# FFN input path: split the normalised rows into fp16 high and low parts first, then transpose both with DMA instead of TensorE

A Trainium2 kernel in raw Bass, reviewed for correctness before it was run.

## The reference

~~~python
import numpy as np
import jax
import jax.numpy as jnp
def _softmax(x, axis=-1):
    return jax.nn.softmax(x, axis=axis)
def _gelu(x):
    return jax.nn.gelu(x, approximate=True)
def _silu(x):
    return jax.nn.silu(x)
def _sigmoid(x):
    return jax.nn.sigmoid(x)
def _layernorm(x, axis=-1, eps=1e-05):
    m = jnp.mean(x, axis=axis, keepdims=True)
    v = jnp.var(x, axis=axis, keepdims=True)
    return (x - m) / jnp.sqrt(v + eps)
def _scatter_add(tgt, idx, src, axis=0):
    return tgt.at[idx].add(src)
def _segment_sum(src, seg, n):
    return jax.ops.segment_sum(src, seg, n)
kernel_name = 'mk_pixart_resid_d1_seqx_r4_dd5409'
def setup_inputs(seed: int=0):
    np.random.seed(seed)
    _w = jnp.asarray
    def _rec_inputs():
        import jax
        import jax.numpy as jnp
        _rk = jax.random.key(seed)
        x = -0.003379 + 0.9984 * jax.random.normal(jax.random.fold_in(_rk, 1), (8, 256, 256), jnp.float32)
        _lenS = 256 - jax.random.randint(jax.random.fold_in(_rk, 7), (8,), 0, max(1, 256 // 4) + 1, jnp.int32)
        _lenS2 = 256 - jax.random.randint(jax.random.fold_in(_rk, 8), (8,), 0, max(1, 256 // 4) + 1, jnp.int32)
        cond_1024 = -0.0142567 + 1.00875 * jax.random.normal(jax.random.fold_in(_rk, 11), (8, 256), jnp.float32)
        _ctx_1024P = jax.random.normal(jax.random.fold_in(_rk, 12), (8, 16, 256), jnp.float32)
        _ctx_1024c = jax.random.dirichlet(jax.random.fold_in(_rk, 512), 0.3 * jnp.ones((16,), jnp.float32), (8, 256))
        _ctx_1024t = jnp.einsum('bsk,bkd->bsd', _ctx_1024c, _ctx_1024P)
        _ctx_1024t = _ctx_1024t * jax.lax.rsqrt(jnp.mean(jnp.square(_ctx_1024t)) + 1e-12) * 0.953939
        ctx_1024 = -5.72187e-05 + 0.999849 * (_ctx_1024t + 0.3 * jax.random.normal(jax.random.fold_in(_rk, 612), (8, 256, 256), jnp.float32))
        return (x, cond_1024, ctx_1024)
    x, cond_1024, ctx_1024 = _rec_inputs()
    def _L0_xcond_setup():
        import jax, jax.numpy as jnp
        import numpy as np
        B, N, K, D, T = (16, 1024, 16, 256, 3)
        EPS_ATTN = 1e-08
        LN_EPS = 1e-05
        def _ln(x, g, b):
            mu = jnp.mean(x, axis=-1, keepdims=True)
            var = jnp.mean(jnp.square(x - mu), axis=-1, keepdims=True)
            return (x - mu) * jax.lax.rsqrt(var + LN_EPS) * g + b
        key = jax.random.key(seed)
        ks = jax.random.split(key, 16)
        w = lambda k, i, o: jax.random.normal(k, (i, o), jnp.float32) * 0.02
        inp = {'x_cls': jax.random.normal(ks[0], (B, D), jnp.float32), 'x': jax.random.normal(ks[1], (B, N, D), jnp.float32), 'noise': jax.random.normal(ks[2], (B, K, D), jnp.float32), 'q_mu': jax.random.normal(ks[3], (1, 1, D), jnp.float32), 'q_logsig': jax.random.normal(ks[4], (1, 1, D), jnp.float32) * 0.02, 'lnkv_g': jnp.ones((D,), jnp.float32), 'lnkv_b': jnp.zeros((D,), jnp.float32), 'lnq_g': jnp.ones((D,), jnp.float32), 'lnq_b': jnp.zeros((D,), jnp.float32), 'lnm_g': jnp.ones((D,), jnp.float32), 'lnm_b': jnp.zeros((D,), jnp.float32), 'lnp_g': jnp.ones((D,), jnp.float32), 'lnp_b': jnp.zeros((D,), jnp.float32), 'wk': w(ks[5], D, D), 'bk': jnp.zeros((D,), jnp.float32), 'wv': w(ks[6], D, D), 'bv': jnp.zeros((D,), jnp.float32), 'wq': w(ks[7], D, D), 'bq': jnp.zeros((D,), jnp.float32), 'wu': w(ks[8], D, D), 'bu': jnp.zeros((D,), jnp.float32), 'w1': w(ks[9], D, D), 'b1': jnp.zeros((D,), jnp.float32), 'w2': w(ks[10], D, D), 'b2': jnp.zeros((D,), jnp.float32)}
        return inp
    _L0_xcond_all = _L0_xcond_setup()
    _L0_xcond_in = {k: v for k, v in _L0_xcond_all.items() if k in ('q_mu', 'q_logsig', 'lnkv_g', 'lnkv_b', 'lnq_g', 'lnq_b', 'lnm_g', 'lnm_b', 'lnp_g', 'lnp_b', 'wk', 'bk', 'wv', 'bv', 'wq', 'bq', 'wu', 'bu', 'w1', 'b1', 'w2', 'b2')}
    del _L0_xcond_all
    def _L0_ffn_setup():
        import jax, jax.numpy as jnp
        import numpy as np
        EPS = 1e-06
        LN_EPS = 1e-05
        def _absmean_core(W):
            gamma = jnp.mean(jnp.abs(W)) + EPS
            Ws = W / gamma
            Wq = jnp.sign(Ws) * jnp.minimum(jnp.round(jnp.abs(Ws)), 1.0)
            return (Wq, gamma)
        @jax.custom_vjp
        def absmean(W):
            return _absmean_core(W)[0]
        def _absmean_fwd(W):
            Wq, gamma = _absmean_core(W)
            return (Wq, gamma)
        def _absmean_bwd(gamma, g):
            return (g / gamma,)
        absmean.defvjp(_absmean_fwd, _absmean_bwd)
        def layernorm(x, w, b, eps=LN_EPS):
            mu = jnp.mean(x, axis=-1, keepdims=True)
            var = jnp.mean((x - mu) ** 2, axis=-1, keepdims=True)
            return (x - mu) * jax.lax.rsqrt(var + eps) * w + b
        key = jax.random.key(seed)
        k1, k2, k3 = jax.random.split(key, 3)
        d, h = (256, 1024)
        B, T = (8, 512)
        return {'x': jax.random.normal(k1, (B, T, d), jnp.float32), 'W_fc': jax.random.normal(k2, (h, d), jnp.float32), 'ln_w': jnp.ones((h,), jnp.float32), 'ln_b': jnp.zeros((h,), jnp.float32), 'W_proj': jax.random.normal(k3, (d, h), jnp.float32)}
    _L0_ffn_all = _L0_ffn_setup()
    _L0_ffn_in = {k: v for k, v in _L0_ffn_all.items() if k in ('W_fc', 'ln_w', 'ln_b', 'W_proj')}
    del _L0_ffn_all
    return {'x': x, 'cond_1024': cond_1024, 'ctx_1024': ctx_1024, 'L0_xcond_q_mu': _L0_xcond_in['q_mu'], 'L0_xcond_q_logsig': _L0_xcond_in['q_logsig'], 'L0_xcond_lnkv_g': _L0_xcond_in['lnkv_g'], 'L0_xcond_lnkv_b': _L0_xcond_in['lnkv_b'], 'L0_xcond_lnq_g': _L0_xcond_in['lnq_g'], 'L0_xcond_lnq_b': _L0_xcond_in['lnq_b'], 'L0_xcond_lnm_g': _L0_xcond_in['lnm_g'], 'L0_xcond_lnm_b': _L0_xcond_in['lnm_b'], 'L0_xcond_lnp_g': _L0_xcond_in['lnp_g'], 'L0_xcond_lnp_b': _L0_xcond_in['lnp_b'], 'L0_xcond_wk': _L0_xcond_in['wk'], 'L0_xcond_bk': _L0_xcond_in['bk'], 'L0_xcond_wv': _L0_xcond_in['wv'], 'L0_xcond_bv': _L0_xcond_in['bv'], 'L0_xcond_wq': _L0_xcond_in['wq'], 'L0_xcond_bq': _L0_xcond_in['bq'], 'L0_xcond_wu': _L0_xcond_in['wu'], 'L0_xcond_bu': _L0_xcond_in['bu'], 'L0_xcond_w1': _L0_xcond_in['w1'], 'L0_xcond_b1': _L0_xcond_in['b1'], 'L0_xcond_w2': _L0_xcond_in['w2'], 'L0_xcond_b2': _L0_xcond_in['b2'], 'L0_ffn_W_fc': _L0_ffn_in['W_fc'], 'L0_ffn_ln_w': _L0_ffn_in['ln_w'], 'L0_ffn_ln_b': _L0_ffn_in['ln_b'], 'L0_ffn_W_proj': _L0_ffn_in['W_proj']}
def reference(x, cond_1024, ctx_1024, L0_xcond_q_mu, L0_xcond_q_logsig, L0_xcond_lnkv_g, L0_xcond_lnkv_b, L0_xcond_lnq_g, L0_xcond_lnq_b, L0_xcond_lnm_g, L0_xcond_lnm_b, L0_xcond_lnp_g, L0_xcond_lnp_b, L0_xcond_wk, L0_xcond_bk, L0_xcond_wv, L0_xcond_bv, L0_xcond_wq, L0_xcond_bq, L0_xcond_wu, L0_xcond_bu, L0_xcond_w1, L0_xcond_b1, L0_xcond_w2, L0_xcond_b2, L0_ffn_W_fc, L0_ffn_ln_w, L0_ffn_ln_b, L0_ffn_W_proj):
    import jax
    import jax.numpy as jnp
    def _L0_xcond_ref(x_cls, x, noise, q_mu, q_logsig, lnkv_g, lnkv_b, lnq_g, lnq_b, lnm_g, lnm_b, lnp_g, lnp_b, wk, bk, wv, bv, wq, bq, wu, bu, w1, b1, w2, b2):
        import jax, jax.numpy as jnp
        import numpy as np
        B, N, K, D, T = (16, 1024, 16, 256, 3)
        EPS_ATTN = 1e-08
        LN_EPS = 1e-05
        def _ln(x, g, b):
            mu = jnp.mean(x, axis=-1, keepdims=True)
            var = jnp.mean(jnp.square(x - mu), axis=-1, keepdims=True)
            return (x - mu) * jax.lax.rsqrt(var + LN_EPS) * g + b
        scale = D ** (-0.5)
        x_in = _ln(x, lnkv_g, lnkv_b)
        k = x_in @ wk + bk
        v = x_in @ wv + bv
        slots = q_mu + jnp.exp(q_logsig) * noise
        for _ in range(T):
            prev = slots
            q = _ln(slots, lnq_g, lnq_b) @ wq + bq
            logits = jnp.einsum('bnd,bkd->bnk', k, q) / scale
            attn = jax.nn.softmax(logits, axis=-1) + EPS_ATTN
            attn = attn / jnp.sum(attn, axis=1, keepdims=True)
            upd = jnp.einsum('bnk,bnd->bkd', attn, v)
            slots = upd @ wu + bu + prev
            h = _ln(slots, lnm_g, lnm_b) @ w1 + b1
            slots = jax.nn.gelu(h, approximate=False) @ w2 + b2 + slots
            slots = _ln(slots + x_cls[:, None, :], lnp_g, lnp_b)
        return slots
    def _L0_ffn_ref(x, W_fc, ln_w, ln_b, W_proj):
        import jax, jax.numpy as jnp
        import numpy as np
        EPS = 1e-06
        LN_EPS = 1e-05
        def _absmean_core(W):
            gamma = jnp.mean(jnp.abs(W)) + EPS
            Ws = W / gamma
            Wq = jnp.sign(Ws) * jnp.minimum(jnp.round(jnp.abs(Ws)), 1.0)
            return (Wq, gamma)
        @jax.custom_vjp
        def absmean(W):
            return _absmean_core(W)[0]
        def _absmean_fwd(W):
            Wq, gamma = _absmean_core(W)
            return (Wq, gamma)
        def _absmean_bwd(gamma, g):
            return (g / gamma,)
        absmean.defvjp(_absmean_fwd, _absmean_bwd)
        def layernorm(x, w, b, eps=LN_EPS):
            mu = jnp.mean(x, axis=-1, keepdims=True)
            var = jnp.mean((x - mu) ** 2, axis=-1, keepdims=True)
            return (x - mu) * jax.lax.rsqrt(var + eps) * w + b
        h = jnp.einsum('btd,hd->bth', x, absmean(W_fc))
        h = jax.nn.gelu(h, approximate=False)
        h = layernorm(h, ln_w, ln_b)
        return jnp.einsum('bth,dh->btd', h, absmean(W_proj))
    x = x + _L0_xcond_ref(cond_1024, ctx_1024, _layernorm(x, axis=-1), L0_xcond_q_mu, L0_xcond_q_logsig, L0_xcond_lnkv_g, L0_xcond_lnkv_b, L0_xcond_lnq_g, L0_xcond_lnq_b, L0_xcond_lnm_g, L0_xcond_lnm_b, L0_xcond_lnp_g, L0_xcond_lnp_b, L0_xcond_wk, L0_xcond_bk, L0_xcond_wv, L0_xcond_bv, L0_xcond_wq, L0_xcond_bq, L0_xcond_wu, L0_xcond_bu, L0_xcond_w1, L0_xcond_b1, L0_xcond_w2, L0_xcond_b2)
    x = x + _L0_ffn_ref(_layernorm(x, axis=-1), L0_ffn_W_fc, L0_ffn_ln_w, L0_ffn_ln_b, L0_ffn_W_proj)
    return x
_drawn_inputs = setup_inputs
def setup_inputs(seed=0):
    import zlib
    import numpy as np
    out = dict(_drawn_inputs(seed))
    spreads = {'L0_xcond_lnkv_g': (1.0, 0.6),
     'L0_xcond_lnkv_b': (0.0, 0.729),
     'L0_xcond_lnq_g': (1.0, 0.6),
     'L0_xcond_lnq_b': (0.0, 0.8),
     'L0_xcond_lnm_g': (1.0, 0.6),
     'L0_xcond_lnm_b': (0.0, 0.8),
     'L0_xcond_lnp_g': (1.0, 0.2),
     'L0_xcond_lnp_b': (0.0, 0.1),
     'L0_xcond_bk': (0.0, 0.337),
     'L0_xcond_bv': (0.0, 0.321),
     'L0_xcond_bq': (0.0, 0.8),
     'L0_xcond_bu': (0.0, 0.1),
     'L0_xcond_b1': (0.0, 0.621),
     'L0_xcond_b2': (0.0, 0.1),
     'L0_ffn_ln_w': (1.0, 0.2),
     'L0_ffn_ln_b': (0.0, 0.1)}
    factors = {'L0_xcond_q_logsig': 8.0}
    for name, (base, spread) in spreads.items():
        noise = np.random.default_rng([zlib.crc32(name.encode()), seed]).standard_normal(out[name].shape)
        drawn = base * np.exp(spread * noise) if base else spread * noise
        out[name] = jnp.asarray(drawn.astype(out[name].dtype))
    for name, factor in factors.items():
        out[name] = (out[name] * factor).astype(out[name].dtype)
    return out
~~~

## The kernel before

This version passed the check below.

Parts that the change does not touch are left out, as marked.

~~~python
from contextlib import ExitStack
import concourse.bass as bass
from concourse import mybir
F32 = mybir.dt.float32
F16 = mybir.dt.float16
ALU = mybir.AluOpType
ACT = mybir.ActivationFunctionType
AX = mybir.AxisListType
B, N, K, D, H = 8, 256, 256, 256, 1024
ROUNDS = 3
P = 128
C2 = D // P
J2 = N // P
HT = H // P
HALF = 512
LOGIT_SCALE = float(D) ** 0.5
EPS_ATTN = 1e-8
LN_EPS = 1e-5
EPS_TERNARY = 1e-6
STEPS = 2 * B
LEAD = 7
WARM_UP = 11
SUM_STEP = 5
CHUNK = 2 * H * D // P // (ROUNDS - 1) // B
RING = 2
COL = {name: C2 * i for i, name in enumerate(
    ["lnkv_g", "lnkv_b", "lnq_g", "lnm_g", "lnm_b", "bk", "bv", "b1"])}
COL_LNB = C2 * len(COL)
NCOL = COL_LNB + HT
ROW = {name: D * i for i, name in enumerate(["bu", "q_mu", "q_logsig", "lnp_g", "lnp_b", "b2"])}
ROWS_EARLY = 3 * D
ROW_LNW = D * len(ROW)
ROW_COND = ROW_LNW + H
NROW = ROW_COND + B * D
def build(nc, x, ctx_in, w_nat, w_tr, w_fc_t, w_proj_t, cols, rows, out):
    with ExitStack() as stack:
        def sb(name, shape, dt=F32):
            return stack.enter_context(nc.sbuf_tensor(name, [P] + shape, dt))
        def sem(name):
            return stack.enter_context(nc.semaphore(name))
        ps_t = [stack.enter_context(nc.psum_tensor(f"ps_t{i}", [P, HALF], F32)) for i in range(2)]
        ps_mid = [stack.enter_context(nc.psum_tensor(f"ps_mid{i}", [P, HALF], F32)) for i in range(2)]
        ps_low = [stack.enter_context(nc.psum_tensor(f"ps_low{i}", [P, 2, HALF], F32)) for i in range(2)]
        X = sb("X", [B, J2, D])
        S = sb("S", [B, J2, D])
        Y = sb("Y", [B, J2, D])
        XH = sb("XH", [B, J2, D])
        KT = sb("KT", [B, C2, N])
        V = sb("V", [B, J2, D + 2])
        XT = sb("XT", [2, C2, K])
        PR = sb("PR", [4, J2, K])
        GT = sb("GT", [4, C2, K])
# ... lines 53 to 65 left out
        bcol = sb("bcol", [C2, P])
        lnbh = sb("lnbh", [HT], F16)
        lnbl = sb("lnbl", [HT], F16)
        lnb_row = sb("lnb_row", [D])
        ckv = sb("ckv", [4, 1])
# ... lines 71 to 78 left out
        cinv = sb("cinv", [B, J2, 1])
        mhalf = sb("mhalf", [J2])
        cond_row = rowv[:, ROW_COND:].rearrange("p (b d) -> p b d", b=B)
        def row(name):
            return rowv[:, ROW[name]:ROW[name] + D]
        def col(name, c):
            return colv[:, COL[name] + c:COL[name] + c + 1]
        WK, WV, WU, W1, W2 = range(5)
        TK, TQ, TV = range(3)
        W1g = wt[:, TK]
        WfT = w3[:, 0:C2 * H].rearrange("p (c h) -> p c h", c=C2)
        WpT = w3[:, C2 * H:].rearrange("p (t d) -> p t d", t=HT)
        Gf = KT[:, :, :, :].rearrange("p b c n -> p (b c n)")[:, 0:2 * H].rearrange("p (r h) -> p r h", r=2)
        GC = KT[:, :, :, :].rearrange("p b c n -> p (b c n)")[:, 2 * H:4 * H].rearrange("p (r h) -> p r h", r=2)
        XR = PR[:, 0:2]
        vf = V[:, :, :, :].rearrange("p b j d -> p (b j d)")
        def halves(at, n):
            return vf[:, at:at + n // 2].bitcast(F16)
        gsum = sb("gsum", [2, 2])
        qsum = sb("qsum", [2, 2])
        gneg = sb("gneg", [2])
        grstd = sb("grstd", [2, 3])
        XTh = halves(0, 2 * C2 * N).rearrange("p (u c k) -> p u c k", u=2, c=C2)
        XTl = halves(C2 * N, 2 * C2 * N).rearrange("p (u c k) -> p u c k", u=2, c=C2)
        GTh = halves(2 * C2 * N, 2 * HT * P).rearrange("p (r t k) -> p r t k", r=2, t=HT)
        GTl = halves(2 * C2 * N + HT * P, 2 * HT * P).rearrange("p (r t k) -> p r t k", r=2, t=HT)
        class Norm:
            def __init__(self, name, slots=B, tiles=J2, applied=None):
                self.tiles = tiles
                self.slots = slots
                self.applied = applied
                self.st = sb(f"{name}_st", [slots, tiles, 2, 6])
                self.mv = sb(f"{name}_mv", [slots, tiles, 2])
                self.ve = sb(f"{name}_ve", [slots, tiles])
                self.nm = sb(f"{name}_nm", [slots, tiles])
                self.ab = sb(f"{name}_ab", [slots, 2, tiles])
                self.stats_done = sem(f"{name}_stats_done")
                self.moments = sem(f"{name}_moments")
                self.chain = sem(f"{name}_chain")
# ... lines 118 to 127 left out
        ffn_in = sem("ffn_in")
        stored = sem("stored")
        consts = sem("consts")
        c_ready = sem("c_ready")
# ... lines 132 to 137 left out
        xm_ready = sem("xm_ready")
        xf_ready = sem("xf_ready")
        x_scaled = sem("x_scaled")
        x_unit = sem("x_unit")
# ... lines 142 to 146 left out
        s_shifted = sem("s_shifted")
        t_ready = sem("t_ready")
        t_copied = sem("t_copied")
        mid_ready = sem("mid_ready")
        mid_read = sem("mid_read")
        low_ready = sem("low_ready")
        low_read = sem("low_read")
        max_ready = sem("max_ready")
        rinv_ready = sem("rinv_ready")
        attn_ready = sem("attn_ready")
        cinv_ready = sem("cinv_ready")
        mag_ready = sem("mag_ready")
        thr_ready = sem("thr_ready")
        below_ready = sem("below_ready")
        tern_ready = sem("tern_ready")
        lnb_parts = sem("lnb_parts")
        lnb_prod = sem("lnb_prod")
        lnb_copied = sem("lnb_copied")
        x1_ready = sem("x1_ready")
        x1_shifted = sem("x1_shifted")
        xth_ready = sem("xth_ready")
        xtl_ready = sem("xtl_ready")
        f1_ready = sem("f1_ready")
        gelu_done = sem("gelu_done")
        gneg_ready = sem("gneg_ready")
        sq_done = sem("sq_done")
        g_chain = sem("g_chain")
        grstd_ready = sem("grstd_ready")
        gc_done = sem("gc_done")
        tg_ready = sem("tg_ready")
        gth_ready = sem("gth_ready")
        gtl_ready = sem("gtl_ready")
        o_ready = sem("o_ready")
        o_done = sem("o_done")
        dve_held, pool_held = sem("dve_held"), sem("pool_held")
        class Norm:
            def __init__(self, name, slots, used, per_item, base=0):
# ... lines 184 to 195 left out
        lnc, lnx = Norm("lnc", 2, xc_ready, 1), Norm("lnx", 2, x_unit, 1)
        lni, lnf = Norm("lni", 2, xq_ready, 1, RING), Norm("lnf", 2, xf_ready, 2)
        lnq, lnm, lnp = (Norm(n, B, None, 0) for n in ("lnq", "lnm", "lnp"))
        x_v = x.rearrange("b (p j) d -> b p (j d)", j=J2)
        c_v = ctx_in.rearrange("b (p j) d -> b p (j d)", j=J2)
        o_v = out.rearrange("b (p j) d -> b p (j d)", j=J2)
        def flat(t, b):
            return t[:, b].rearrange("p j d -> p (j d)")
        def early(n):
            return isinstance(n, int) and n < 2
        def pairs(eng, step, start=0, lo=1, hi=B // 2 - 1):
            for b in range(start, 2 * lo):
                step(b, b % 2, b, None)
            with eng.Fori(lo, hi) as i:
                for u in range(2):
                    step(2 * i + u, u, None, None)
            for b in range(2 * hi, B):
                step(b, b % 2, None, b)
        def in_rounds(eng, step):
            for s in range(LEAD):
                step(0, s, False)
            with eng.Fori(0, ROUNDS - 1) as t:
                for s in range(LEAD, STEPS + LEAD):
                    step(t, s, False)
            for s in range(LEAD, STEPS + LEAD):
                step(ROUNDS - 1, s, True)
        def item(t, s, lag, last):
            i = s - lag
            if i < 0 or (last and i >= STEPS):
                return None
            return t + (i // STEPS), (i // B) % 2, i % B
        def ring(t, half, b):
            return t * STEPS + (B + half * B + b)
        T_FFN = B + ROUNDS * STEPS
        FFN_STEP = STEPS + 1
        def bn_rows(dve, ln, at, tiles):
            dve.sem_inc(dve_held, 1)
            for j in range(J2):
                dve.bn_stats(ln.st[:, at, j], tiles[:, j]).then_inc(ln.stats_done, 1)
        def bn_sum(dve, ln, n, at):
            if ln.slots == 2 and not early(n):
                dve.wait_ge(ln.coef, n + (ln.base - 1))
            dve.wait_ge(ln.stats_done, J2 * n + J2)
            dve.sem_inc(dve_held, 1)
            for j in range(J2):
                dve.bn_aggr(ln.mv[:, at, j], ln.st[:, at, j]).then_inc(ln.moments, 1)
        def ln_coef(pool, ln, n, at, shift=True):
            if ln.slots == 2 and not early(n):
                pool.wait_ge(ln.used, n * ln.per_item + (ln.base - ln.per_item))
# ... lines 245 to 247 left out
            if not shift:
                pool.wait_ge(ln.chain, n + 1)
                pool.tensor_tensor(ln.ab[:, at, 0], ln.ve[:, at], mhalf[:], ALU.pow).then_inc(ln.coef, 1)
                return
            pool.tensor_scalar(ln.nm[:, at], ln.mv[:, at, :, 0], -1.0, None, ALU.mult).then_inc(ln.chain, 1)
            pool.wait_ge(ln.chain, n * 3 + 2)
            pool.tensor_tensor(ln.ab[:, at, 0], ln.ve[:, at], mhalf[:], ALU.pow).then_inc(ln.chain, 1)
            pool.wait_ge(ln.chain, n * 3 + 3)
            pool.tensor_tensor(ln.ab[:, at, 1], ln.nm[:, at], ln.ab[:, at, 0], ALU.mult).then_inc(ln.coef, 1)
        def ln_apply(act, ln, n, at, src, dst, ready):
            act.wait_ge(ln.coef, n + (1 + ln.base))
            for j in range(J2):
                last = act.activation(dst[:, j], src[:, j], ACT.Identity,
                                      bias=ln.ab[:, at, 1, j:j + 1], scale=ln.ab[:, at, 0, j:j + 1])
            last.then_inc(ready, 1)
        def centre_gain(dve, ln, n, at, src, dst, gain, done):
            dve.wait_ge(ln.moments, J2 * n + J2)
            for j in range(J2):
                dve.scalar_tensor_tensor(out=dst[:, j], in0=src[:, j], scalar=ln.mv[:, at, j, 0:1], in1=gain,
                                         op0=ALU.subtract, op1=ALU.mult).then_inc(done, 1)
        def blocks_t(pe, dst, src):
            for c in range(C2):
                for j in range(J2):
                    last = pe.transpose(dst[:, c * K + j * P:c * K + (j + 1) * P],
                                        src[:, j, c * P:(c + 1) * P], ident[:])
            last.then_inc(t_ready, 1)
        def product(pe, dst, lhs_t, rhs, n=D):
            for m in range(2):
                for c in range(2):
                    last = pe.matmul(dst(m), lhs_t[:, c, m * P:(m + 1) * P], rhs[:, c, 0:n],
                                     start=(c == 0), stop=(c == 1))
            return last
        def side(ps):
            return lambda m: ps[:, m * D:(m + 1) * D]
        def copy_xt(act, s, u):
            act.wait_ge(t_ready, s + 1)
            act.wait_ge(mid_ready, s + 1)
            act.activation(XT[:, u].rearrange("p c k -> p (c k)"), ps_t[u][:], ACT.Copy).then_inc(t_copied, 1)
        FOLD_CK, FOLD_CV, FOLD_K, FOLD_V, FOLD_ALL = 3, 8, 10, 12, 15
        TERN_ALL = (ROUNDS - 1) * B
        block = stack.enter_context(nc.Block())
        @block.sync
        def _(sp):
            def load(dst, src, s, b):
                if b >= 2:
                    sp.wait_ge(s[b % 2], 16 * (b // 2))
                sp.dma_start(flat(dst, b), src[b]).then_inc(s[b % 2], 16)
            load(S, c_v, ctx_in_sem, 0)
            load(S, c_v, ctx_in_sem, 1)
            sp.wait_ge(wk_in, 16)
            for b in range(B):
                load(X, x_v, x_in_sem, b)
                if b + 2 < B:
                    load(S, c_v, ctx_in_sem, b + 2)
            sp.dma_start(wn[:, W1:W2 + 1].rearrange("p w c d -> p w (c d)"),
                         w_nat[3:5].rearrange("w p n -> p w n")).then_inc(mlp_in, 16)
            sp.dma_start(rowv[:, ROWS_EARLY:], rows[ROWS_EARLY:].rearrange("(a n) -> a n", a=1)
                         .broadcast_to([P, NROW - ROWS_EARLY])).then_inc(rows_in, 16)
            sp.dma_start(wf[:, 0:C2 * H], w_fc_t).then_inc(ffn_in, 16)
            sp.dma_start(wf[:, C2 * H:], w_proj_t).then_inc(ffn_in, 16)
            with sp.Fori(0, B) as b:
                sp.wait_ge(o_done, 2 * b + 2)
                sp.dma_start(o_v[b], flat(X, b)).then_inc(stored, 16)
            sp.wait_ge(stored, 16 * B)
        @block.gpsimd
        def _(pool):
            pool.memset(ident[:], 0.0).then_inc(consts, 1)
            pool.memset(ones[:], 1.0).then_inc(consts, 1)
            pool.memset(mhalf[:], -0.5).then_inc(consts, 1)
            pool.memset(V[:, :, :, D:D + 1], 1.0).then_inc(consts, 1)
            pool.wait_ge(consts, 1)
            pool.affine_select(out=ident[:], in_=ident[:], compare_op=ALU.not_equal, fill=1.0, base=0,
                               pattern=[[-1, P]], channel_multiplier=1).then_inc(consts, 1)
            pool.wait_ge(consts, 5)
            pool.sem_inc(lni.coef, RING)
            def prologue(b, u, first, last):
                if last is None:
                    ln_coef(pool, lnc, b + 2, u)
                if first is None:
                    ln_coef(pool, lni, b - 2, u)
                if last is None or last < B - 1:
                    ln_coef(pool, lnx, b + 1, 1 - u, shift=False)
                pool.wait_ge(x_unit, b + 1)
# ... lines 331 to 336 left out
            def rstd_g(r, rt):
                if not early(r):
                    pool.wait_ge(o_done, r - 1)
                pool.wait_ge(sq_done, 2 * r + 2)
                pool.sem_inc(pool_held, 1)
# ... lines 342 to 349 left out
            def ffn(b, u, rt, last=None):
                if rt == 0:
                    rstd_g(2 * b - 1, 1)
                else:
                    if last is None:
                        ln_coef(pool, lnf, b + 2, u, shift=False)
                    rstd_g(2 * b, 0)
                    pool.wait_ge(xf_ready, 2 * b + 2)
                    pool.sem_inc(pool_held, 1)
                    pool.tensor_tensor(flat(X, b), flat(X, b), lnb_out[:].rearrange("p j d -> p (j d)"),
# ... lines 360 to 416 left out
        def _(act):
            def load(dst, src, s):
                act.dma_start(dst, src).then_inc(s, 16)
            load(wt[:, TK:TQ + 1].rearrange("p w c d -> p w (c d)"), w_tr[0:2].rearrange("w p n -> p w n"), wkq_in)
            load(colv[:], cols, cols_in)
# ... lines 422 to 424 left out
            load(rowv[:, 0:ROWS_EARLY], rows[0:ROWS_EARLY].rearrange("(a n) -> a n", a=1)
                 .broadcast_to([P, ROWS_EARLY]), bu_in)
            act.sem_inc(t_copied, RING)
            act.sem_inc(mid_read, 2 * RING)
            act.sem_inc(xq_ready, RING)
            ln_apply(act, lnc, 0, 0, S[:, 0], XR[:, 0], xc_ready)
            act.wait_ge(bu_in, 16)
            act.activation(row("q_logsig"), row("q_logsig"), ACT.Exp).then_inc(sig_ready, 1)
            copy_xt(act, 0, 0)
            ln_apply(act, lnc, 1, 1, S[:, 1], XR[:, 1], xc_ready)
            def prologue(b, u, first, last):
                if last is None or last < B - 1:
                    copy_xt(act, b + 1, 1 - u)
                if last is None:
                    ln_apply(act, lnc, b + 2, u, S[:, b + 2], XR[:, u], xc_ready)
                act.wait_ge(lnx.coef, b + 1)
                act.wait_ge(x_scaled, J2 * b + J2)
                act.activation(XH[:, b, 1], XH[:, b, 1], ACT.Copy, scale=lnx.ab[:, u, 0, 1:2]).then_inc(x_unit, 1)
                if first is None:
                    ln_apply(act, lni, b - 2, u, Y[:, b - 2], XH[:, b - 2], xq_ready)
                act.wait_ge(w_fold, FOLD_K)
                act.wait_ge(mid_ready, b + (1 + RING))
                for c in range(C2):
                    act.activation(KT[:, b, c], ps_mid[u][:, c * N:(c + 1) * N], ACT.Identity,
                                   bias=kbias[:, c:c + 1], scale=kgain[:, c:c + 1]).then_inc(mid_read, 1)
            pairs(act, prologue)
            def copy_high(b, u):
                act.wait_ge(t_ready, b + (T_FFN + 1))
                if not early(b):
                    act.wait_ge(f1_ready, 4 * b - 4)
                act.activation(XTh[:, u].rearrange("p c k -> p (c k)"), ps_t[0][:], ACT.Copy).then_inc(xth_ready, 1)
            def gelu_half(r, rt, h):
                act.wait_ge(f1_ready, 2 * r + (h + 1))
                if not early(r):
                    act.wait_ge(gc_done, 2 * r - 2)
                act.activation(Gf[:, rt, h * HALF:(h + 1) * HALF], ps_mid[h][:], ACT.Gelu,
                               accum_out=gsum[:, rt, h:h + 1]).then_inc(gelu_done, 1)
            def square_half(r, rt, h):
                act.wait_ge(gneg_ready, r + 1)
                if not early(r):
                    act.wait_ge(grstd_ready, r - 1)
                act.activation(flat(XH, 2 * rt + h), Gf[:, rt, h * HALF:(h + 1) * HALF], ACT.Square, bias=gneg[:, rt:rt + 1],
                               accum_out=qsum[:, rt, h:h + 1]).then_inc(sq_done, 1)
            def high_half(r, rt, h):
                act.wait_ge(tg_ready, 2 * r + (h + 1))
                if not early(r):
                    act.wait_ge(o_ready, r - 1)
                act.activation(GTh[:, rt, 4 * h:4 * h + 4].rearrange("p t k -> p (t k)"), ps_low[rt][:, h],
                               ACT.Copy).then_inc(gth_ready, 1)
            def ffn(b, u, rt, last=None):
                r = 2 * b + rt
                gelu_half(r, rt, 0)
                gelu_half(r, rt, 1)
                if not (isinstance(r, int) and r == 0):
                    high_half(r - 1, 1 - rt, 0)
                    high_half(r - 1, 1 - rt, 1)
                square_half(r, rt, 0)
                square_half(r, rt, 1)
                if rt == 0 and (last is None or last < B - 1):
                    copy_high(b + 1, 1 - u)
            def into_ffn(s):
# ... lines 486 to 496 left out
            def rounds(t, s, last):
# ... lines 498 to 513 left out
                if it := item(t, s, 1, last):
# ... lines 515 to 519 left out
                    else:
                        act.wait_ge(mid_ready, n + (1 + RING))
                    if b >= 4:
                        act.wait_ge(low_ready, n - 4 + 1)
# ... lines 524 to 543 left out
        def _(dve):
# ... lines 545 to 590 left out
            def prologue(b, u, first, last):
# ... lines 592 to 601 left out
                centre_gain(dve, lnx, b, u, X[:, b], XH[:, b], row("q_logsig"), x_scaled)
                if last is None or last < B - 1:
                    bn_sum(dve, lnx, b + 1, 1 - u)
                dve.wait_ge(low_ready, b + 1)
                if isinstance(b, int) and b == 0:
                    dve.wait_ge(w_fold, FOLD_V)
                dve.tensor_tensor(V[:, b, :, 0:D], ps_low[u][:, 0].rearrange("p (j d) -> p j d", j=J2), vbias[:],
# ... lines 609 to 614 left out
            def w1_fold():
                dve.wait_ge(mlp_in, 16)
                for c in range(C2):
                    dve.tensor_scalar(W1g[:, c], wn[:, W1, c], col("lnm_g", c), None, ALU.mult).then_inc(w_fold, 1)
                dve.wait_ge(w_prod, 7)
                dve.tensor_tensor(b1fold[:], ps_low[0][:, 1, 0:2], colv[:, COL["b1"]:COL["b1"] + 2],
                                  ALU.add).then_inc(w_fold, 1)
                dve.tensor_copy(lnbh[:], colv[:, COL_LNB:COL_LNB + HT]).then_inc(lnb_parts, 1)
                dve.wait_ge(lnb_parts, 1)
                dve.tensor_tensor(lnbl[:], colv[:, COL_LNB:COL_LNB + HT], lnbh[:], ALU.subtract).then_inc(lnb_parts, 1)
            def stats_f(b, u):
                dve.wait_ge(x1_ready, J2 * b + J2)
                bn_rows(dve, lnf, u, X[:, b])
                bn_sum(dve, lnf, b, u)
            def apply_f(b, u):
                dve.wait_ge(lnf.coef, b + 1)
                if not early(b):
                    dve.wait_ge(t_ready, b + (T_FFN - 1))
                for j in range(J2):
                    dve.tensor_scalar(XR[:, u, j], X[:, b, j], lnf.mv[:, u, j, 0:1], lnf.ab[:, u, 0, j:j + 1],
                                      ALU.subtract, ALU.mult).then_inc(xf_ready, 1)
            def low_parts(b, u):
                dve.wait_ge(xth_ready, b + 1)
                if not early(b):
                    dve.wait_ge(f1_ready, 4 * b - 4)
                dve.tensor_tensor(XTl[:, u].rearrange("p c k -> p (c k)"), ps_t[0][:],
                                  XTh[:, u].rearrange("p c k -> p (c k)"), ALU.subtract).then_inc(xtl_ready, 1)
            def centre(r, rt):
                dve.wait_ge(gelu_done, 2 * r + 2)
                if not early(r):
                    dve.wait_ge(sq_done, 2 * r - 2)
                dve.tensor_scalar(gneg[:, rt:rt + 1], gsum[:, rt, 0:1], gsum[:, rt, 1:2], -1.0 / H,
                                  ALU.add, ALU.mult).then_inc(gneg_ready, 1)
                if not early(r):
                    dve.wait_ge(tg_ready, 2 * r - 2)
                dve.wait_ge(gneg_ready, r + 1)
                for h in range(2):
                    dve.scalar_tensor_tensor(out=GC[:, rt, h * HALF:(h + 1) * HALF],
                                             in0=Gf[:, rt, h * HALF:(h + 1) * HALF], scalar=gneg[:, rt:rt + 1],
                                             in1=rowv[:, ROW_LNW + h * HALF:ROW_LNW + (h + 1) * HALF],
                                             op0=ALU.add, op1=ALU.mult).then_inc(gc_done, 1)
            def low_half(r, rt, h):
# ... lines 657 to 659 left out
                dve.tensor_tensor(GTl[:, rt, 4 * h:4 * h + 4].rearrange("p t k -> p (t k)"), ps_low[rt][:, h],
                                  GTh[:, rt, 4 * h:4 * h + 4].rearrange("p t k -> p (t k)"), ALU.subtract)\
                   .then_inc(gtl_ready, 1)
            def result(b, r, rt, ps=ps_t[1]):
                dve.wait_ge(o_ready, r + 1)
                dve.wait_ge(grstd_ready, r + 1)
                dve.wait_ge(x1_shifted, b + 1)
                dve.scalar_tensor_tensor(out=X[:, b, rt], in0=ps[:, 0:D], scalar=grstd[:, rt, 2:3],
                                         in1=X[:, b, rt], op0=ALU.mult, op1=ALU.add).then_inc(o_done, 1)
            def ffn(b, u, rt, last=None):
                r = 2 * b + rt
                first = isinstance(b, int) and b == 0
                if rt == 0 and last is None:
                    stats_f(b + 2, u)
# ... lines 674 to 711 left out
            def rounds(t, s, last):
# ... lines 713 to 720 left out
                GAIN_EARLY, GAIN_LATE = [0, 1], []
# ... lines 722 to 724 left out
                if it := item(t, s, 2, last):
                    r, half, b = it
                    if half == 0:
                        dve.wait_ge(mid_read, ring(r, half, b) * 2 + (2 + 2 * RING))
                        dve.reciprocal(rinv[:, b], rsum[:, b]).then_inc(rinv_ready, 1)
                if not last:
# ... lines 731 to 742 left out
                if it := item(t, s, 1, last):
                    r, half, b = it
                    if half == 0:
                        dve.wait_ge(mid_ready, ring(r, half, b) + (1 + RING))
                        dve.tensor_reduce(nmax[:, b], ps_mid[b % 2][:].rearrange("p (j k) -> p j k", j=J2), AX.X,
                                          ALU.max, negate=True).then_inc(max_ready, 1)
# ... lines 749 to 756 left out
                if it := item(t, s, 3, last):
# ... lines 758 to 771 left out
                    else:
                        dve.wait_ge(s_shifted, r * (J2 * B) + (J2 * b + J2))
                        dve.tensor_tensor(flat(S, b), ps[:, 0], flat(S, b), ALU.add).then_inc(low_read, 2)
                        if chunk is not None:
                            ternary_below(t * B + k, cut)
                        ln = lnp
                    if not last:
                        gain(item(t, s, 5, last), GAIN_LATE)
                    dve.wait_ge(low_read, 2 * n + (2 + 2 * RING))
                    bn_rows(dve, ln, b, S[:, b])
                    if chunk is not None:
# ... lines 783 to 800 left out
            def ternary_above(n, cut, done):
                dve.wait_ge(below_ready, n + 1)
                dve.scalar_tensor_tensor(out=w3[:, cut], in0=wf[:, cut], scalar=thr_now(0, n), in1=below[:, chunk_slot[0]],
                                         op0=ALU.is_gt, op1=ALU.subtract).then_inc(tern_ready, 1)
            def thr_now(sign, n):
                return thr[:, sign, bass.ds(n_pass[0], 1)]
# ... lines 807 to 820 left out
        def _(pe):
            pe.sem_inc(mid_ready, RING)
            def column(dst, w, v):
                for m in range(C2):
                    for c in range(C2):
# ... lines 826 to 828 left out
            def context_t(b, u):
                pe.wait_ge(xc_ready, b + 1)
                pe.wait_ge(t_copied, b + 1)
                blocks_t(pe, ps_t[u], XR[:, u])
            pe.wait_ge(consts, 2)
            for _ in range(WARM_UP):
                pe.matmul(ps_t[1][:, 0:P], ones[:], ones[:], start=True, stop=True)
            pe.wait_ge(wkq_in, 16)
            product(pe, side(ps_mid[0]), wt[:, TK], wt[:, TQ]).then_inc(w_prod, 1)
            pe.wait_ge(cols_in, 16)
            pe.wait_ge(wk_in, 16)
            column(ps_low[0][:, 0], wn[:, WK], lambda c: col("lnkv_b", c)).then_inc(w_prod, 1)
            pe.wait_ge(wvu_in, 32)
            product(pe, side(ps_mid[1]), wt[:, TV], wn[:, WU]).then_inc(w_prod, 1)
            column(ps_low[0][:, 1], wn[:, WV], lambda c: col("lnkv_b", c)).then_inc(w_prod, 1)
            pe.wait_ge(consts, 5)
# ... lines 845 to 851 left out
            def keys_values(b, u):
                pe.wait_ge(t_copied, b + (1 + RING))
                if isinstance(b, int) and b == 0:
                    pe.wait_ge(w_fold, FOLD_V)
                pe.wait_ge(low_read, 2 * b + 2)
                product(pe, side(ps_low[u][:, 0]), XT[:, u], Wvu).then_inc(low_ready, 1)
                pe.wait_ge(mid_read, 2 * b + 2)
                product(pe, side(ps_mid[u]), Wkq, XT[:, u]).then_inc(mid_ready, 1)
            def prologue(b, u, first, last):
                if last is None or last < B - 1:
                    context_t(b + 1, 1 - u)
                keys_values(b, u)
            pairs(pe, prologue)
            pe.wait_ge(mlp_in, 16)
            pe.wait_ge(low_read, 2 * (B - 1) + 2 * RING)
            column(ps_low[0][:, 1], wn[:, W1], lambda c: col("lnm_b", c)).then_inc(w_prod, 1)
            def rows_t(b, u):
                pe.wait_ge(xf_ready, 2 * b + 2)
                if isinstance(b, int) and b == 0:
                    pe.wait_ge(t_copied, T_FFN + RING)
                else:
                    pe.wait_ge(xtl_ready, b)
                blocks_t(pe, ps_t[0], XR[:, u])
            def fc(b, u, r, rt):
                if rt == 0:
                    pe.wait_ge(xtl_ready, b + 1)
                for h in range(2):
                    if isinstance(r, int) and r == 0:
                        pe.wait_ge(mid_read, 2 * T_FFN + 2 * RING)
                    else:
                        pe.wait_ge(gelu_done, 2 * r + (h - 1))
                    parts = [(c, part) for c in range(C2) for part in (XTh, XTl)]
                    for k, (c, part) in enumerate(parts):
                        last = pe.matmul(ps_mid[h][:], part[:, u, c, rt * P:(rt + 1) * P],
                                         WfT[:, c, h * HALF:(h + 1) * HALF], start=(k == 0), stop=(k == 3))
                    last.then_inc(f1_ready, 1)
            def hidden_t(r, rt):
                for h in range(2):
                    pe.wait_ge(gc_done, 2 * r + (h + 1))
                    if not early(r):
                        pe.wait_ge(gtl_ready, 2 * r + (h - 3))
                    elif h == 0:
                        pe.wait_ge(low_read, 2 * (T_FFN - 1 + r) + 2 * RING)
                    elif r == 0:
                        pe.wait_ge(lnb_copied, 3)
                    for k in range(4):
                        last = pe.transpose(ps_low[rt][:, h, k * P:(k + 1) * P],
                                            GC[:, rt, (4 * h + k) * P:(4 * h + k + 1) * P], ident[:])
                    last.then_inc(tg_ready, 1)
            def proj(r, rt, ps=ps_t[1]):
                pe.wait_ge(gtl_ready, 2 * r + 2)
                if ps is ps_t[1] and not (isinstance(r, int) and r == 0):
                    pe.wait_ge(o_done, r)
                for k in range(HT):
                    for part in (GTh, GTl):
                        last = pe.matmul(ps[:, 0:D], part[:, rt, k], WpT[:, k],
                                         start=(k == 0 and part is GTh), stop=(k == HT - 1 and part is GTl))
                last.then_inc(o_ready, 1)
            def ffn(b, u, rt, last=None):
                r = 2 * b + rt
                first = isinstance(b, int) and b == 0
                fc(b, u, r, rt)
                if rt == 1 or not first:
                    hidden_t(r - 1, 1 - rt)
                if rt == 0 and (last is None or last < B - 1):
                    rows_t(b + 1, 1 - u)
                if not first:
                    proj(r - 2, rt)
            def into_ffn(s):
                if s == STEPS - 4:
                    pe.wait_ge(tern_ready, TERN_ALL)
                    pe.wait_ge(lnb_parts, 2)
                    for k in range(HT):
                        for part in (lnbh, lnbl):
                            last = pe.matmul(ps_low[0][0:1, 1, 0:D], part[:, k:k + 1], WpT[:, k],
                                             start=(k == 0 and part is lnbh), stop=(k == HT - 1 and part is lnbl))
                    last.then_inc(lnb_prod, 1)
                if s == STEPS - 3:
                    pe.wait_ge(lnb_copied, 1)
                    pe.matmul(ps_low[0][:, 1, D:2 * D], ones[0:1, :], lnb_row[0:1, :], start=True, stop=True)\
                      .then_inc(lnb_prod, 1)
                if s == STEPS - 1:
                    rows_t(0, 0)
                if s in (FFN_STEP, FFN_STEP + 1):
                    ffn(0, 0, s - FFN_STEP)
            def rounds(t, s, last):
                if it := item(t, s, 0, last):
                    r, half, b = it
                    if half == 0:
                        pe.wait_ge(xq_ready, r * B + (b + 1 + RING))
                    else:
                        pe.wait_ge(xm_ready, r * B + (b + 1))
                    pe.wait_ge(t_copied, ring(r, half, b) + 1)
                    blocks_t(pe, ps_t[b % 2], XH[:, b])
                if it := item(t, s, 1, last):
                    r, half, b = it
                    n = ring(r, half, b)
                    pe.wait_ge(t_copied, n + (1 + RING))
                    pe.wait_ge(mid_read, 2 * n + 2)
                    if half == 0:
                        product(pe, side(ps_mid[b % 2]), KT[:, b], XT[:, b % 2]).then_inc(mid_ready, 1)
                    else:
                        product(pe, side(ps_mid[b % 2]), W1g, XT[:, b % 2]).then_inc(mid_ready, 1)
                if it := item(t, s, 3, last):
                    r, half, b = it
                    n = ring(r, half, b)
                    ps = ps_low[b % 2]
                    if half == 0:
                        pe.wait_ge(attn_ready, r * (J2 * B) + (J2 * b + J2))
                        pe.wait_ge(low_read, 2 * n + 2)
                        if isinstance(t, int) and s == 3 and not last:
                            pe.wait_ge(w_fold, FOLD_ALL)
                        if isinstance(t, int) and s == SUM_STEP and not last:
                            pe.wait_ge(mag_ready, 2)
                            pe.matmul(ps[:, 1, D + 2:D + 4], ones[:], absum[:], start=True, stop=True)
                        product(pe, lambda m: ps[:, m, 0:D + 1], PR[:, b % 4], V[:, b], D + 1).then_inc(low_ready, 1)
                    else:
                        pe.wait_ge(mid_read, 2 * n + (2 + 2 * RING))
                        pe.wait_ge(low_read, 2 * n + 2)
                        product(pe, side(ps[:, 0]), GT[:, b % 4], wn[:, W2]).then_inc(low_ready, 1)
# ... lines 972 to 981 left out
def kernel(**inputs):
# ... lines 983 to 1004 left out
    aps = [nc.dram_tensor(k, v.shape, mybir.dt.from_np(v.dtype), kind="ExternalInput").ap() for k, v in arrays.items()]
    out = nc.dram_tensor("out", g["x"].shape, F32, kind="ExternalOutput").ap()
# ... lines 1007 to 1010 left out
~~~

## The change

The FFN's first matmul needs the normalised rows transposed, in two fp16 parts whose sum keeps nearly fp32 precision. The change makes both parts in row layout, in the idle `PR[:, 2]` and `PR[:, 3]`, and lets two DMA transposes per batch item on the SP queue write them into `XTh` and `XTl`. This takes the fp32 transposes off TensorE and the PSUM reads off ScalarE and VectorE. The output stores are unrolled and run two items behind the transposes on the same queue.

~~~diff
--- before.py
+++ after.py
@@ -90,17 +90,21 @@
         WpT = w3[:, C2 * H:].rearrange("p (t d) -> p t d", t=HT)
         Gf = KT[:, :, :, :].rearrange("p b c n -> p (b c n)")[:, 0:2 * H].rearrange("p (r h) -> p r h", r=2)
         GC = KT[:, :, :, :].rearrange("p b c n -> p (b c n)")[:, 2 * H:4 * H].rearrange("p (r h) -> p r h", r=2)
         XR = PR[:, 0:2]
+        def half_words(t, n):
+            return t.rearrange("p j k -> p (j k)").bitcast(F16).rearrange("p (u j d) -> p u j d", u=n, j=J2)
+        XRh = half_words(PR[:, 2], 2)
+        XRl = half_words(PR[:, 3], 2)
         vf = V[:, :, :, :].rearrange("p b j d -> p (b j d)")
         def halves(at, n):
             return vf[:, at:at + n // 2].bitcast(F16)
         gsum = sb("gsum", [2, 2])
         qsum = sb("qsum", [2, 2])
         gneg = sb("gneg", [2])
         grstd = sb("grstd", [2, 3])
-        XTh = halves(0, 2 * C2 * N).rearrange("p (u c k) -> p u c k", u=2, c=C2)
-        XTl = halves(C2 * N, 2 * C2 * N).rearrange("p (u c k) -> p u c k", u=2, c=C2)
+        XTh = halves(0, 2 * C2 * N).rearrange("p (u j c k) -> p u j c k", u=2, j=J2, c=C2)
+        XTl = halves(C2 * N, 2 * C2 * N).rearrange("p (u j c k) -> p u j c k", u=2, j=J2, c=C2)
         GTh = halves(2 * C2 * N, 2 * HT * P).rearrange("p (r t k) -> p r t k", r=2, t=HT)
         GTl = halves(2 * C2 * N + HT * P, 2 * HT * P).rearrange("p (r t k) -> p r t k", r=2, t=HT)
         class Norm:
             def __init__(self, name, slots=B, tiles=J2, applied=None):
@@ -163,10 +167,11 @@
         lnb_prod = sem("lnb_prod")
         lnb_copied = sem("lnb_copied")
         x1_ready = sem("x1_ready")
         x1_shifted = sem("x1_shifted")
-        xth_ready = sem("xth_ready")
-        xtl_ready = sem("xtl_ready")
+        xrh_ready = sem("xrh_ready")
+        xrl_ready = sem("xrl_ready")
+        xt_in = [sem(f"xt_in{u}") for u in range(2)]
         f1_ready = sem("f1_ready")
         gelu_done = sem("gelu_done")
         gneg_ready = sem("gneg_ready")
         sq_done = sem("sq_done")
@@ -225,8 +230,10 @@
                 return None
             return t + (i // STEPS), (i // B) % 2, i % B
         def ring(t, half, b):
             return t * STEPS + (B + half * B + b)
+        def xt_landed(b, u):
+            return 16 * b + (32 - 16 * u)
         T_FFN = B + ROUNDS * STEPS
         FFN_STEP = STEPS + 1
         def bn_rows(dve, ln, at, tiles):
             dve.sem_inc(dve_held, 1)
@@ -304,11 +311,23 @@
             sp.dma_start(rowv[:, ROWS_EARLY:], rows[ROWS_EARLY:].rearrange("(a n) -> a n", a=1)
                          .broadcast_to([P, NROW - ROWS_EARLY])).then_inc(rows_in, 16)
             sp.dma_start(wf[:, 0:C2 * H], w_fc_t).then_inc(ffn_in, 16)
             sp.dma_start(wf[:, C2 * H:], w_proj_t).then_inc(ffn_in, 16)
-            with sp.Fori(0, B) as b:
-                sp.wait_ge(o_done, 2 * b + 2)
-                sp.dma_start(o_v[b], flat(X, b)).then_inc(stored, 16)
+            def rows_t(b):
+                u = b % 2
+                sp.wait_ge(xrh_ready, b + 1)
+                sp.wait_ge(xrl_ready, b + 1)
+                if b >= 2:
+                    sp.wait_ge(f1_ready, 4 * b - 4)
+                for dst, src in ((XTh, XRh), (XTl, XRl)):
+                    sp.dma_start_transpose(dst[:, u].rearrange("p j c k -> p (j c) k"),
+                                           src[:, u].rearrange("p j d -> p (j d)")).then_inc(xt_in[u], 16)
+            for b in range(B + 2):
+                if b < B:
+                    rows_t(b)
+                if b >= 2:
+                    sp.wait_ge(o_done, 2 * b - 2)
+                    sp.dma_start(o_v[b - 2], flat(X, b - 2)).then_inc(stored, 16)
             sp.wait_ge(stored, 16 * B)
         @block.gpsimd
         def _(pool):
             pool.memset(ident[:], 0.0).then_inc(consts, 1)
@@ -448,12 +467,13 @@
                     act.activation(KT[:, b, c], ps_mid[u][:, c * N:(c + 1) * N], ACT.Identity,
                                    bias=kbias[:, c:c + 1], scale=kgain[:, c:c + 1]).then_inc(mid_read, 1)
             pairs(act, prologue)
             def copy_high(b, u):
-                act.wait_ge(t_ready, b + (T_FFN + 1))
+                act.wait_ge(xf_ready, 2 * b + 2)
                 if not early(b):
-                    act.wait_ge(f1_ready, 4 * b - 4)
-                act.activation(XTh[:, u].rearrange("p c k -> p (c k)"), ps_t[0][:], ACT.Copy).then_inc(xth_ready, 1)
+                    act.wait_ge(xt_in[u], xt_landed(b - 2, u))
+                act.activation(XRh[:, u].rearrange("p j d -> p (j d)"), XR[:, u].rearrange("p j d -> p (j d)"),
+                               ACT.Copy).then_inc(xrh_ready, 1)
             def gelu_half(r, rt, h):
                 act.wait_ge(f1_ready, 2 * r + (h + 1))
                 if not early(r):
                     act.wait_ge(gc_done, 2 * r - 2)
@@ -628,18 +648,19 @@
                 bn_sum(dve, lnf, b, u)
             def apply_f(b, u):
                 dve.wait_ge(lnf.coef, b + 1)
                 if not early(b):
-                    dve.wait_ge(t_ready, b + (T_FFN - 1))
+                    dve.wait_ge(xrh_ready, b - 1)
+                    dve.wait_ge(xrl_ready, b - 1)
                 for j in range(J2):
                     dve.tensor_scalar(XR[:, u, j], X[:, b, j], lnf.mv[:, u, j, 0:1], lnf.ab[:, u, 0, j:j + 1],
                                       ALU.subtract, ALU.mult).then_inc(xf_ready, 1)
             def low_parts(b, u):
-                dve.wait_ge(xth_ready, b + 1)
+                dve.wait_ge(xrh_ready, b + 1)
                 if not early(b):
-                    dve.wait_ge(f1_ready, 4 * b - 4)
-                dve.tensor_tensor(XTl[:, u].rearrange("p c k -> p (c k)"), ps_t[0][:],
-                                  XTh[:, u].rearrange("p c k -> p (c k)"), ALU.subtract).then_inc(xtl_ready, 1)
+                    dve.wait_ge(xt_in[u], xt_landed(b - 2, u))
+                dve.tensor_tensor(XRl[:, u].rearrange("p j d -> p (j d)"), XR[:, u].rearrange("p j d -> p (j d)"),
+                                  XRh[:, u].rearrange("p j d -> p (j d)"), ALU.subtract).then_inc(xrl_ready, 1)
             def centre(r, rt):
                 dve.wait_ge(gelu_done, 2 * r + 2)
                 if not early(r):
                     dve.wait_ge(sq_done, 2 * r - 2)
@@ -864,26 +885,19 @@
             pairs(pe, prologue)
             pe.wait_ge(mlp_in, 16)
             pe.wait_ge(low_read, 2 * (B - 1) + 2 * RING)
             column(ps_low[0][:, 1], wn[:, W1], lambda c: col("lnm_b", c)).then_inc(w_prod, 1)
-            def rows_t(b, u):
-                pe.wait_ge(xf_ready, 2 * b + 2)
-                if isinstance(b, int) and b == 0:
-                    pe.wait_ge(t_copied, T_FFN + RING)
-                else:
-                    pe.wait_ge(xtl_ready, b)
-                blocks_t(pe, ps_t[0], XR[:, u])
             def fc(b, u, r, rt):
                 if rt == 0:
-                    pe.wait_ge(xtl_ready, b + 1)
+                    pe.wait_ge(xt_in[u], xt_landed(b, u))
                 for h in range(2):
                     if isinstance(r, int) and r == 0:
                         pe.wait_ge(mid_read, 2 * T_FFN + 2 * RING)
                     else:
                         pe.wait_ge(gelu_done, 2 * r + (h - 1))
                     parts = [(c, part) for c in range(C2) for part in (XTh, XTl)]
                     for k, (c, part) in enumerate(parts):
-                        last = pe.matmul(ps_mid[h][:], part[:, u, c, rt * P:(rt + 1) * P],
+                        last = pe.matmul(ps_mid[h][:], part[:, u, rt, c],
                                          WfT[:, c, h * HALF:(h + 1) * HALF], start=(k == 0), stop=(k == 3))
                     last.then_inc(f1_ready, 1)
             def hidden_t(r, rt):
                 for h in range(2):
@@ -912,10 +926,8 @@
                 first = isinstance(b, int) and b == 0
                 fc(b, u, r, rt)
                 if rt == 1 or not first:
                     hidden_t(r - 1, 1 - rt)
-                if rt == 0 and (last is None or last < B - 1):
-                    rows_t(b + 1, 1 - u)
                 if not first:
                     proj(r - 2, rt)
             def into_ffn(s):
                 if s == STEPS - 4:
@@ -929,10 +941,8 @@
                 if s == STEPS - 3:
                     pe.wait_ge(lnb_copied, 1)
                     pe.matmul(ps_low[0][:, 1, D:2 * D], ones[0:1, :], lnb_row[0:1, :], start=True, stop=True)\
                       .then_inc(lnb_prod, 1)
-                if s == STEPS - 1:
-                    rows_t(0, 0)
                 if s in (FFN_STEP, FFN_STEP + 1):
                     ffn(0, 0, s - FFN_STEP)
             def rounds(t, s, last):
                 if it := item(t, s, 0, last):
~~~

## The check

The check is the build for the chip, then a run in the instruction-level simulator with its race detector on. The run must end, and the outputs must be finite and agree with the reference within bounds. The ways it can end:

A. it passes
B. a data race: two accesses to the same memory (SBUF, PSUM or DRAM) that nothing orders, a PSUM bank conflict among them
C. a semaphore race: a wait that different increments can meet, or an increment or clear that is not ordered with a wait and can change what the wait sees
D. deadlock or hang: instructions wait on each other for ever, whether the build finds the cycle, the simulator stops, or the run times out
E. NaN or inf turns up in an output or on the way
F. wrong values: finite, but they differ from the reference by more than the check allows
G. a read of memory that was never written or still holds another tile's data, or an access out of bounds
H. the build refuses the kernel: no space, an operand or instruction that the hardware rules do not allow, or a check of the builder such as low-precision accumulation
I. the chip stops the program with an error

## The review, before the run

**DMA transpose operands (least trust).** `sp.dma_start_transpose(dst[:, u].rearrange("p j c k -> p (j c) k"), ...)` takes a [128, 512] fp16 source and a [128, 4, 128] destination.
- By the Trainium skill's "DMA: Bandwidth & Descriptors", a plain DMA transpose must come from SP or ACT, write SBUF, use 2-byte data and a partition count divisible by 16, and be 32-byte aligned. All hold. `X`, `S`, `Y`, `XH` and `KT` take 16384 bytes each per partition, `V` takes 16512 = 32·516 and `XT` 4096. The views sit at multiples of 1024 bytes.
- If source column n·128+p lands at `out[p, n, :]`, then n = 2j+c. `part[:, u, rt, c]` is then the block that the old code read at `[c, rt*P:(rt+1)*P]`. No shown line proves that the builder accepts this 3-D form with that mapping.
- All transposes are on one stream, so the rule against two transposing streams is kept.

**`xt_in[u]` counts.** Each item adds 32 to its parity's semaphore.
- `16 * b + (32 - 16 * u)` gives 32, 64, 96, 128 for b = 0, 2, 4, 6 and the same for 1, 3, 5, 7.
- The next pair on a parity is issued only after `xrh_ready` and `xrl_ready` reach b+3. Both producers have by then waited for the previous pair, and `f1_ready >= 4b+4` shows that TensorE passed its wait. Increments from different items cannot mix, and 32 needs both DMAs complete.

**`XR` reuse.** `apply_f(b)` waits for `xrh_ready` and `xrl_ready` at b-1, so both readers of item b-2 are done. `low_parts` reads rows that VectorE wrote itself. Its `xrh_ready` wait orders this through ScalarE's wait `xf_ready >= 2b+2`.

**`XRh`/`XRl` reuse.** ScalarE and VectorE both wait for `xt_landed(b - 2, u)`, so the DMAs have finished reading. For b = 0 and 1 there is no wait. The last earlier readers are TensorE's products on `PR` for items 6 and 7 of the final round. They precede the second-half product of item 0, whose `low_ready` leads to `xf_ready`.

**`XTh`/`XTl` reuse.** For b >= 2, SP waits `f1_ready >= 4b-4`, exactly four increments for each item through b-2. The two views cover words 0 to 1023 of `V`, inside items 0 and 1 (1032 words). These were last read before the same chain.

**SP order and deadlock.** The order is rows 0, 1, 2, store 0, rows 3, store 1, and so on.
- Before rows b, SP needs `o_done >= 2b-4`. In step 2b-1 TensorE's `proj(2b-3)` already waited for `o_done >= 2b-3`, so SP cannot hold up `fc(b)` in a cycle.
- All eight stores are issued (b-2 = 0 to 7), each after `2(b-2)+2` results.
- `copy_high` now waits on `xf_ready`, which the removed TensorE transposes waited on themselves. It stays in place, and no new cycle appears.
- `apply_f(b+2)` needs `low_parts(b)`, which must come first because `centre(2b)` depends on `fc(b)`.

**PSUM.** `ps_t[0]` leaves the regular FFN path. The last round copy is covered by TensorE's `t_copied` wait of n+1+RING. The waits on `ps_mid`, `ps_low` and `ps_t[1]` are unchanged. The lost `xf_ready` wait on TensorE guarded only the transpose's source.

**`t_ready`.** It now stops at `T_FFN`. Both visible waits beyond that were replaced.

**Shapes and numerics.** `PR[:, 2]` has 512 fp32 words, or 1024 halves = 2·2·256. Both parts are fully written before the DMA. Splitting before an exact permutation gives the same fp16 values as splitting after it. The wait expressions are linear in the loop variable, as elsewhere.

**Remaining doubts.** Besides the 3-D transpose form, an omitted line could still name `xth_ready` or `xtl_ready`, or use `PR[:, 2:4]` late. Nothing visible suggests either.

A 0.64, B 0.07, C 0.03, D 0.05, E 0.01, F 0.07, G 0.02, H 0.10, I 0.01

Forecast: A.

## The result

The version passed the check. It also gave the right result on a Trainium2 chip.

## Why

The run settles the place that the review trusted least. The build accepted `sp.dma_start_transpose(dst[:, u].rearrange("p j c k -> p (j c) k"), ...)`, and right values in the simulator and on the chip are what one expects if source column n·128+p lands at `[p, n, :]`. With n = 2j+c that is the block `part[:, u, rt, c]` which the matmul reads. Keeping the old `(u c j k)` order in `XTh` while the DMA wrote j before c would have swapped the two middle blocks, giving finite wrong values (not run).

**Completion counts.** Each item adds 2 × 16 = 32 to the semaphore of its parity. `16 * b + (32 - 16 * u)` gives 32, 64, 96, 128 over b = 0, 2, 4, 6 and again over b = 1, 3, 5, 7. A wait therefore asks for the full sum of every pair issued on that parity so far.

The next pair on a parity cannot add early. SP waits for `f1_ready` at 4b-4, and TensorE reaches that count only after its own wait for item b-2. ScalarE and VectorE pass theirs before `xrh_ready` and `xrl_ready` reach b+1.

**`XTh` and `XTl` while still read.** `fc` adds two to `f1_ready` for each row tile, so four per item. Items 0 to b-2 are b-1 items, which makes 4b-4. ScalarE's printed order implies that wait as well: `copy_high` for item b runs in the `ffn` step of row tile 2b-2, after `gelu_half` has waited for `f1_ready` at 4b-2, so `xrh_ready` at b+1 already covers 4b-4. SP's own wait states the guard at the place where the DMA is issued.

For b = 0 and 1 there is no such wait. The slots are words 0 to 1023 of `V`, whose last readers are the attention products of items 0 and 1 in the final round. They come on TensorE before the second-half product of item 0, which leads to `x1_ready`, `xf_ready`, `xrh_ready` and the DMA.

**`PR` as scratch.** `XR` is `PR[:, 0:2]`, and the new parts use `PR[:, 2]` and `PR[:, 3]`. Slots 2 and 3 last held attention weights of items 6 and 7, and their products also precede that second-half product. `copy_high` starts behind `act.wait_ge(xf_ready, 2 * b + 2)`.

From item 2 on, `xt_landed(b - 2, u)` holds both writers until the DMAs have read `XRh` and `XRl`. `XR` itself is held by the `xrl_ready` wait in `apply_f`. The `xrh_ready` wait beside it adds nothing, since `low_parts` has already waited for that count.

**SP as one in-order queue.** Stores and transposes now share it. Transposes of item b stand behind store b-3, which needs `o_done` 2b-4.

On TensorE, `fc` for item b opens step 2b, and `proj(2b-3)` in step 2b-1 has already waited for `o_done` 2b-3. So SP's wait is met before TensorE needs the transposes.

With store b placed directly after the transposes of b, SP would hold the transposes of item 1 behind `o_done` 2. That count needs `proj(1)` in step 3, while `fc` for item 1 is earlier, in step 2: a deadlock (not run).

**Left open.** VectorE's order of `low_parts`, `apply_f`, `centre` and `result` is in omitted lines. That no cycle runs through them follows from the run that ended, not from a line. The runs do not say whether the change saves time.

## On a chip

Two transposing DMA streams in flight together can silently corrupt each other on silicon with good status, as the Trainium skill's "DMA: Bandwidth & Descriptors" states; nothing shown says whether the simulator would reveal it. Among the lines printed above only SP issues DMA transposes. The chip run gave the right result, but no timing is shown and no run count is stated, so speed and repeatability rest on nothing shown.

## The review in hindsight

The forecast of A was right. Two steps decided it: the count "32, 64, 96, 128 for b = 0, 2, 4, 6", tied to `f1_ready` so that no later pair can help meet a wait, and the comparison of SP's `o_done` 2b-4 with TensorE's earlier wait of 2b-3. The mapping n = 2j+c was worked out correctly, and the 3-D transpose form was rightly named as the open point.

One step was thinner than it reads. The review says of `low_parts(b)` that it "must come first because `centre(2b)` depends on `fc(b)`". That places `low_parts(b)` before `centre(2b)`, but it does not place `apply_f(b+2)` after either of them. The VectorE order is in omitted lines, so "no new cycle appears" was partly an inference. The run confirmed it.

## What to carry to other kernels

When a transpose moves from TensorE to a DMA, recheck three things: the block order that the consumer indexes, the wait that frees the destination, and the wait that frees the source. Give each slot its own completion semaphore and wait for the full sum of 16 per DMA, so that increments of another slot cannot meet the wait; check also that no later DMA on the same slot can be issued before every waiter has passed. If loads and stores share an in-order queue, count the lag: what a store waits for must already be reachable before the consumer needs the next load.
